# A change to a kernel

A Trainium2 kernel in raw Bass. Each change is traced through the code before it is run; then its result is given, and at the end why.

## The inputs

The reference program's inputs, by name, type and shape:

~~~text
x: float32 [4, 512, 256]
cond_1024: float32 [4, 256]
L0_cond_adaln_mamba_w: float32 [256, 768]
L0_cond_adaln_mamba_b: float32 [768]
L0_cond_adaln_mlp_w: float32 [256, 768]
L0_cond_adaln_mlp_b: float32 [768]
L0_cond_mlp_w1: float32 [256, 512]
L0_cond_mlp_w2: float32 [256, 512]
L0_cond_mlp_w3: float32 [512, 256]
L0_cond_fwd_in_w: float32 [256, 1024]
L0_cond_fwd_xproj_w: float32 [512, 640]
L0_cond_fwd_dt_bias: float32 [512]
L0_cond_fwd_A_log: float32 [512, 64]
L0_cond_fwd_D: float32 [512]
L0_cond_fwd_out_w: float32 [512, 256]
L0_cond_bwd_in_w: float32 [256, 1024]
L0_cond_bwd_xproj_w: float32 [512, 640]
L0_cond_bwd_dt_bias: float32 [512]
L0_cond_bwd_A_log: float32 [512, 64]
L0_cond_bwd_D: float32 [512]
L0_cond_bwd_out_w: float32 [512, 256]
L1_cond_mat_qkv_w: float32 [768, 256]
L1_cond_q_bias: float32 [256]
L1_cond_v_bias: float32 [256]
L1_cond_scale_mul: float32 [1, 16, 1, 1]
L1_cond_proj_w: float32 [256, 256]
L1_cond_proj_b: float32 [256]
L1_cond_ada_w: float32 [1536, 256]
L1_cond_ada_b: float32 [1536]
L1_cond_fc1_w: float32 [1024, 256]
L1_cond_fc1_b: float32 [1024]
L1_cond_fc2_w: float32 [256, 1024]
L1_cond_fc2_b: float32 [256]
~~~

## The kernel

This version passes the check below. Parts that the changes do not touch are left out, as marked.

~~~python
from contextlib import ExitStack
import concourse.bass as bass
from concourse import mybir
F32 = mybir.dt.float32
BF16 = mybir.dt.bfloat16
ALU = mybir.AluOpType
ACT = mybir.ActivationFunctionType
AX = mybir.AxisListType
P = 128
B = 4
L = 512
D = 256
DI = 512
NS = 64
HID = 512
FF = 1024
H = 16
HD = D // H
TT = L // P
KD = D // P
KI = DI // P
KH = HID // P
KF = FF // P
LANE = 32
HG = P // LANE
NG = H // HG
STEPS = TT * NG
VW = HD + 1
PARTS = 3
QUAD = 32
RING = 4
CREDIT = RING + 1
EPS_MAMBA = 1e-5
EPS_LN = 1e-6
EPS_NORM = 1e-12
MAX_SCALE_MUL = 4.605170185988092
SHIFT, SCALE = 0, 1
GATE_MAMBA, GATE_MLP, GAMMA1, GAMMA2 = range(4)
Q_BIAS, V_BIAS, PROJ_B, FC2_B = range(4)
INPUTS = {
# ... lines 41 to 62 left out
def build(nc, inp, out):
    ctx = ExitStack()
    with ctx:
        def sb(name, shape, dtype=F32):
            return ctx.enter_context(nc.sbuf_tensor(name, shape, dtype))
        def sem(name):
            return ctx.enter_context(nc.semaphore(name))
        ident = sb("ident", [P, P])
# ... lines 71 to 80 left out
        xproj_w0 = sb("xproj_w0", [P, KI, DI + 2 * NS])
        xproj_w1 = sb("xproj_w1", [P, KI, DI + 2 * NS])
        xproj_w = [xproj_w0, xproj_w1]
        w12 = xproj_w0[:].rearrange("p k n -> p (k n)")[:, 0:2 * KD * HID].rearrange("p (w k n) -> p w k n", w=2, k=KD)
        dt_b = sb("dt_b", [P, 2, KI])
# ... lines 86 to 101 left out
        x_ssm = sb("x_ssm", [P, TT, D])
        x_mlp = sb("x_mlp", [P, TT, D])
# ... lines 104 to 110 left out
        x_norm = sb("x_norm", [P, TT, D])
        h_t = sb("h_t", [P, KD, L])
        xs = sb("xs", [P, KI, L])
        silu_z = sb("silu_z", [P, KI, L])
        dt = sb("dt", [P, KI, L])
        dtx = sb("dtx", [P, KI, L])
        bc_rest = sb("bc_rest", [P, L])
        bc_parts = sb("bc_parts", [P, PARTS, L], BF16)
        bc_stack = sb("bc_stack", [PARTS * QUAD, P // QUAD, L], BF16)
        y_gated = sb("y_gated", [P, 2, KI, L])
        scan_in = sb("scan_in", [P, 2 * RING, L])
        decay = scan_in[:, 0:RING, :]
        inflow = scan_in[:, RING:2 * RING, :]
        state = sb("state", [P, RING, L])
        c_rows = sb("c_rows", [P, 2, L])
        log_part = state
        readout = xs
        mod_w = y_gated[:, :, :, :].rearrange("p a k l -> p (a k l)").rearrange("p (k i w d) -> p k i w d", k=KD, i=4, w=2)
        gate_w = log_part[:, :, :].rearrange("p k l -> p (k l)").rearrange("p (k g d) -> p k g d", k=KD, g=4)
        gate_b = c_rows[:, :, :].rearrange("p a (g d) -> p (a g) d", d=D)
        gated = x_norm
        qk = xs[:, :, :]
        qk_sq = silu_z[:, :, :]
        v_ones = sb("v_ones", [P, TT, H, VW])
        qk_pad = scan_in[:, :, :].rearrange("p r l -> p (r l)").rearrange("p (t g c) -> p t g c", t=TT, g=2 * NG)
        norm_sq = sb("norm_sq", [P, TT, 2 * H])
        norm = sb("norm", [P, TT, 2 * H])
# ... lines 138 to 152 left out
        banks = [ctx.enter_context(nc.psum_tensor(f"bank{i}", [P, 512], F32)) for i in range(8)]
# ... lines 154 to 157 left out
        w12_loaded = sem("w12_loaded")
# ... lines 159 to 161 left out
        out_stored = sem("out_stored")
# ... lines 163 to 188 left out
        xproj_mm = sem("xproj_mm")
        dt_relu = sem("dt_relu")
        dt_abs = sem("dt_abs")
        dt_exp = sem("dt_exp")
        dt_log = sem("dt_log")
        dt_ready = sem("dt_ready")
        dtx_ready = sem("dtx_ready")
        bc_ready = sem("bc_ready")
        bc_stacked = sem("bc_stacked")
        bc_spread = sem("bc_spread")
        c_copied = sem("c_copied")
        decay_ready = sem("decay_ready")
        inflow_ready = sem("inflow_ready")
        scanned = sem("scanned")
        read_out = sem("read_out")
# ... lines 204 to 238 left out
        FIRST = ["cond", "mod_w", "mod_b", "gate_w", "gate_b"]
        SSM = ["in_w1", "xproj_w1", "dt_b", "a_log", "d_skip", "out_w"]
        REST = ["w3", "qkv_w", "row_b", "scale_mul", "proj_w", "fc1_b", "fc2_w"]
# ... lines 242 to 244 left out
        ROWS = ("gate_b", "row_b", "scale_mul")
        def load(eng, name, signal):
            if name[-1] in "01":
                src = inp[name[:-1]][int(name[-1])]
            else:
                src = inp[name].partition_broadcast(P) if name in ROWS else inp[name]
            if name == "scale_mul":
                src = inp[name][0, :].partition_broadcast(P)
            eng.dma_start(home[name], src).then_inc(signal, 16)
        RES = 4
# ... lines 255 to 259 left out
        def _(sp):
            sp.sem_inc(out_stored, 16)
            for name in FIRST:
                load(sp, name, first_loaded)
            sp.dma_start(x_in[:], x_rows[0]).then_inc(x_loaded, 16)
            load(sp, "in_w0", in0_loaded)
            load(sp, "xproj_w0", xproj0_loaded)
            for name in SSM:
                load(sp, name, ssm_loaded)
            for name in REST:
                load(sp, name, rest_loaded)
            def stack(n):
                sp.wait_ge(bc_ready, (n + 1) * 5)
                for q in range(P // QUAD):
                    for part in range(PARTS):
                        sp.dma_start(bc_stack[part * QUAD:(part + 1) * QUAD, q, :],
                                     bc_parts[q * QUAD:(q + 1) * QUAD, part, :]).then_inc(bc_stacked, 16)
            def turns(b, last):
                stack(b * 2)
                sp.wait_ge(xproj_mm, b * 2 * (KI + 1) + KI + 1)
                load(sp, "w12", w12_loaded)
                sp.dma_start(fc1_w[:], inp["fc1_w"]).then_inc(fc1_loaded, 16)
                stack(b * 2 + 1)
                if not last:
                    sp.wait_ge(res_ready, (b * RES + 1) * 2)
                    sp.dma_start(x_in[:], x_rows[b + 1]).then_inc(x_loaded, 16)
                    sp.wait_ge(mlp_mm, (b + 1) * 2 * KH)
                    load(sp, "xproj_w0", xproj0_loaded)
                    sp.wait_ge(fc1_mm, (b + 1) * KF)
                    load(sp, "in_w0", in0_loaded)
                sp.wait_ge(res_ready, (b * RES + RES) * 2)
                sp.dma_start(out_rows[b], x_out[:]).then_inc(out_stored, 16)
            with sp.Fori(0, B - 1) as b:
                turns(b, False)
            turns(B - 1, True)
            sp.wait_ge(out_stored, 16 * (B + 1))
        @block.gpsimd
        def _(pool):
            pool.memset(ident[:], 0.0).then_inc(ident_zero, 1)
            pool.memset(v_ones[:], 1.0).then_inc(ones_ready, 1)
            pool.wait_ge(ident_zero, 1)
            pool.affine_select(out=ident[:], in_=ident[:], compare_op=ALU.not_equal, fill=1.0, base=0,
                               pattern=[[-1, P]], channel_multiplier=1).then_inc(ident_ready, 1)
            pool.wait_ge(ident_ready, 1)
            for q in range(PARTS):
                rows = slice(q * QUAD, (q + 1) * QUAD)
                pool.tensor_copy(row_pick[rows, :], ident[rows, rows]).then_inc(ident_ready, 1)
                pool.wait_ge(ident_ready, 2 + q)
            pool.wait_ge(ssm_loaded, 16 * len(SSM))
            for d in range(2):
                for k in range(KI):
                    pool.tensor_scalar(d_diag[:, d, k, :], ident[:], d_skip[:, d, k:k + 1], None,
                                       ALU.mult).then_inc(diag_ready, 1)
            pool.sem_inc(read_out, CREDIT)
            with pool.Fori(0, B) as b:
                for d in range(2):
                    n = b * 2 + d
                    for k in range(KI):
                        pool.wait_ge(dt_ready, n * KI + k + 1)
                        pool.tensor_tensor(dtx[:, k, :], dt[:, k, :], xs[:, k, :], ALU.mult).then_inc(dtx_ready, 1)
                    pool.wait_ge(dtx_ready, (n + 1) * KI)
                    pool.sem_inc(wait_over, 1)
                    with pool.Fori(0, NS // 2) as i:
                        for j in range(2):
                            row = n * NS + i * 2 + j
                            pool.wait_ge(c_copied, row + 1 + 2)
                            for k in range(KI):
                                pool.wait_ge(scanned, row * KI + k + 1 + CREDIT)
                                pool.wait_ge(summed, (n + row) * KI + k + 1)
                                pool.tensor_tensor(readout[:, k, :], state[:, k, :], c_rows[:, j, :],
                                                   ALU.mult).then_inc(read_out, 1)
                pool.wait_ge(y_ready, (b + 1) * 2 * KI)
                pool.sem_inc(wait_over, 1)
                pool.memset(qk_pad[:], 0.0).then_inc(pads_ready, 1)
                for t in range(TT):
                    pool.wait_ge(qk_ready, b * TT + t + 1)
                    pool.tensor_tensor(qk_sq[:, t, :], qk[:, t, :], qk[:, t, :], ALU.mult).then_inc(sq_ready, 1)
        @block.scalar
        def _(act):
            act.wait_ge(first_loaded, 16 * len(FIRST))
            act.activation(silu_cond[:], cond[:], ACT.Silu).then_inc(cond_ready, 1)
            act.wait_ge(ssm_loaded, 16 * len(SSM))
            act.activation(a_exp[:], a_log[:], ACT.Exp).then_inc(a_exp_done, 1)
            act.wait_ge(cap_ready, 1)
            act.activation(q_scale[:], scale_cap[:], ACT.Exp).then_inc(q_scale_ready, 1)
            def ln(b, i):
                n = b * 4 + i
                act.wait_ge(ln_var, n + 1)
                act.activation(std[:], var_eps[:], ACT.Sqrt).then_inc(ln_std, 1)
                act.wait_ge(ln_turned, n + 1)
                act.activation(h_t[:, 1, :], banks[1][:], ACT.Identity, bias=mod[:, i, SHIFT, 1, bass.ds(b, 1)],
                               scale=mod[:, i, SCALE, 1, bass.ds(b, 1)]).then_inc(ln_ready, 1)
            act.sem_inc(c_copied, 2)
            act.wait_ge(mod_ready, 2)
            act.wait_ge(gate_ready, 4 * B)
            act.wait_ge(a_ready, 1)
            a_pairs = a_neg[:].rearrange("p d k (j i) -> p d k j i", j=2)
            with act.Fori(0, B) as b:
                ln(b, 0)
                for d in range(2):
                    n = b * 2 + d
                    for m in range(2 * KI):
                        act.wait_ge(in_mm, n * 2 * KI + m + 1)
                        to = xs[:, m, :] if m < KI else silu_z[:, m - KI, :]
                        act.activation(to, banks[m][:], ACT.Silu).then_inc(in_ready, 1)
                    for k in range(KI):
                        act.wait_ge(dt_relu, n * KI + k + 1)
                        act.activation(log_part[:, k, :], banks[k][:], ACT.Abs,
                                       bias=dt_b[:, d, k:k + 1]).then_inc(dt_abs, 1)
                    act.wait_ge(dt_abs, (n + 1) * KI)
                    act.activation(log_part[:], log_part[:], ACT.Exp, scale=-1.0).then_inc(dt_exp, 1)
                    act.wait_ge(dt_exp, n + 1)
                    act.activation(log_part[:], log_part[:], ACT.Ln, bias=1.0).then_inc(dt_log, 1)
                    act.wait_ge(dt_ready, (n + 1) * KI)
                    with act.Fori(0, NS // 2) as i:
                        for j in range(2):
                            row = n * NS + i * 2 + j
                            act.wait_ge(bc_spread, row + 1)
                            act.wait_ge(read_out, (row - 1) * KI + CREDIT)
                            act.activation(c_rows[:, j, :], banks[2 + j][:], ACT.Copy).then_inc(c_copied, 1)
                            for k in range(KI):
                                act.wait_ge(scanned, row * KI + k + 1 + CREDIT - RING)
                                act.activation(decay[:, k, :], dt[:, k, :], ACT.Exp,
                                               scale=a_pairs[:, d, k, j, bass.ds(i, 1)]).then_inc(decay_ready, 1)
                ln(b, 1)
                for m in range(KH):
# ... lines 386 to 390 left out
                for i in range(0, 2 * NG, 2):
                    act.wait_ge(qk_turned, b * 2 * NG + i + 1)
                    to = q_t[:, i, :] if i < NG else k_t[:, i - NG, :]
                    act.activation(to, banks[i][:], ACT.Copy).then_inc(qk_t_ready, 1)
                for u in range(STEPS):
                    n = b * STEPS + u
                    act.wait_ge(neg_ready, n + 1)
                    for i in range(HG):
                        act.activation(probs[:, i, :], banks[i][:], ACT.Exp,
                                       bias=neg_max[:, u % 2, i:i + 1]).then_inc(probs_ready, 1)
                    for i in range(0, HG, 2):
                        act.wait_ge(probs_turned, n * HG + i + 1)
                        act.activation(probs_t[:, i, :], banks[4 + i % 3][:], ACT.Copy).then_inc(probs_t_even, 1)
                act.wait_ge(o_turned, b + 1)
                act.activation(o_t[:, 1, :], banks[1][:], ACT.Copy).then_inc(o_t_ready, 1)
                ln(b, 3)
                for m in range(KF):
                    act.wait_ge(fc1_mm, b * KF + m + 1)
                    act.activation(gelu_h[:, m, :], banks[m][:], ACT.Gelu, bias=fc1_b[:, m:m + 1]).then_inc(fc1_ready, 1)
        @block.tensor
        def _(pe):
            pe.wait_ge(ident_ready, 1 + PARTS)
            pe.wait_ge(first_loaded, 16 * len(FIRST))
            pe.wait_ge(cond_ready, 1)
            for i in range(4):
                c = cond if i < 2 else silu_cond
                for w in range(2):
                    for f in range(KD):
                        at = ((i * 2 + w) * KD + f) * B
                        for kc in range(KD):
                            last = pe.matmul(banks[0][:, at:at + B], mod_w[:, kc, i, w, f * P:(f + 1) * P], c[:, kc, :],
# ... lines 422 to 436 left out
            pe.wait_ge(diag_ready, 2 * KI)
            def ln(b, i):
                n = b * 4 + i
                for t in range(TT):
                    pe.wait_ge(ln_norm, n * TT + t + 1)
                    for f in range(KD):
                        last = pe.transpose(banks[f][:, t * P:(t + 1) * P], x_norm[:, t, f * P:(f + 1) * P], ident[:])
                last.then_inc(ln_turned, 1)
                pe.wait_ge(ln_ready, (n + 1) * KD)
            def spread(n, i, j):
                row = n * NS + i * 2 + j
                pe.wait_ge(inflow_ready, (row - 1) * KI + CREDIT)
                pe.wait_ge(c_copied, row + 1)
                pick = row_pick[:, bass.ds(i, 1)].to_broadcast([PARTS * QUAD, P])
                for c in range(2):
                    last = pe.matmul(banks[2 * c + j][:], pick, bc_stack[:, c * NS // QUAD + j, :], start=True, stop=True)
                last.then_inc(bc_spread, 1)
            def sums(n, s, channels):
                row = n * NS + s
                for k in channels:
                    pe.wait_ge(read_out, row * KI + k + 1 + CREDIT)
                    pe.matmul(banks[4 + k][:], ident[:], readout[:, k, :], start=False, stop=True,
                              skip_group_check=True).then_inc(summed, 1)
            def residual_rows(lhs, rhs, steps):
                for t in range(TT):
                    for c in range(steps):
                        last = pe.matmul(banks[t // 2][:, (t % 2) * D:(t % 2 + 1) * D], lhs(c, t), rhs(c),
                                         start=(c == 0), stop=(c == steps - 1))
                    if t % 2:
                        last.then_inc(res_mm, 1)
            with pe.Fori(0, B) as b:
                ln(b, 0)
                for d in range(2):
# ... lines 470 to 475 left out
                    for m in range(2 * KI):
                        for kc in range(KD):
                            last = pe.matmul(banks[m][:], in_w[d][:, kc, m * P:(m + 1) * P], h_t[:, kc, :],
                                             start=(kc == 0), stop=(kc == KD - 1))
                        last.then_inc(in_mm, 1)
                    pe.wait_ge(in_ready, (n + 1) * 2 * KI)
                    for m in range(KI + 1):
                        for kc in range(KI):
                            last = pe.matmul(banks[m][:], xproj_w[d][:, kc, m * P:(m + 1) * P], xs[:, kc, :],
                                             start=(kc == 0), stop=(kc == KI - 1))
                        last.then_inc(xproj_mm, 1)
                    pe.wait_ge(bc_stacked, (n + 1) * 16 * PARTS * P // QUAD)
                    pe.wait_ge(dt_abs, (n + 1) * KI)
                    pe.wait_ge(dt_relu, (n + 1) * KI)
                    for k in range(KI):
                        pe.matmul(banks[4 + k][:], d_diag[:, d, k, :], xs[:, k, :], start=True,
                                  stop=True).then_inc(summed, 1)
                    spread(n, 0, 0)
                    spread(n, 0, 1)
                    with pe.Fori(0, NS // 2 - 1) as i:
                        for j in range(2):
                            sums(n, i * 2 + j, range(KI - 1))
                            spread(n, i + 1, j)
                            sums(n, i * 2 + j, range(KI - 1, KI))
                    for j in range(2):
                        sums(n, NS - 2 + j, range(KI))
                pe.wait_ge(y_ready, (b + 1) * 2 * KI)
                residual_rows(lambda c, t: y_gated[:, c // KI, c % KI, t * P:(t + 1) * P],
                              lambda c: out_w[:, c // KI, c % KI, :], 2 * KI)
                ln(b, 1)
                pe.wait_ge(rest_loaded, 16 * len(REST))
                pe.wait_ge(w12_loaded, 16 * (b + 1))
# ... lines 508 to 530 left out
                pe.wait_ge(qk_t_ready, (b + 1) * 2 * NG)
                def scores(t, g):
                    n = b * STEPS + t * NG + g
                    if t or g:
                        pe.wait_ge(probs_ready, n * HG)
                    for i in range(HG):
                        a = slice(i * LANE, i * LANE + HD)
                        last = pe.matmul(banks[i][:], q_t[a, g, t * P:(t + 1) * P], k_t[a, g, :], start=True, stop=True)
                    last.then_inc(scores_mm, 1)
                def turn(t, g):
                    n = b * STEPS + t * NG + g
                    for i in range(HG):
                        pe.wait_ge(probs_ready, n * HG + i + 1)
                        if i == 3:
                            pe.wait_ge(probs_t_even, n * 2 + 1)
                        for kt in range(TT):
                            last = pe.transpose(banks[4 + i % 3][:, kt * P:(kt + 1) * P],
                                                probs[:, i, kt * P:(kt + 1) * P], ident[:])
                        last.then_inc(probs_turned, 1)
                def weigh(t, g):
                    n = b * STEPS + t * NG + g
                    pe.wait_ge(probs_t_even, (n + 1) * 2)
                    pe.wait_ge(probs_t_odd, (n + 1) * 2)
                    if t or g:
                        pe.wait_ge(o_ready, n)
                    for i in range(HG):
                        for kt in range(TT):
                            last = pe.matmul(banks[7][:, i * VW:(i + 1) * VW], probs_t[:, i, kt * P:(kt + 1) * P],
                                             v_ones[:, kt, g * HG + i, :], start=(kt == 0), stop=(kt == TT - 1))
                    last.then_inc(pv_mm, 1)
# ... lines 561 to 584 left out
        def _(dve):
            dve.wait_ge(first_loaded, 16 * len(FIRST))
            dve.wait_ge(mod_mm, 1)
            dve.tensor_tensor(mod[:].rearrange("p i w f b -> p (i w f) b"),
                              banks[0][:, 0:16 * B].rearrange("p (g b) -> p g b", b=B),
                              mod_b[:].rearrange("p i w f -> p (i w f)").unsqueeze(2).to_broadcast([P, 16, B]),
                              ALU.add).then_inc(mod_sum, 1)
            dve.wait_ge(mod_sum, 1)
            one_plus = mod[:, :, SCALE, :, :].rearrange("p i f b -> p i (f b)")
            dve.tensor_scalar(one_plus, one_plus, 1.0, None, ALU.add).then_inc(mod_ready, 2)
            for b in range(B):
                for g in range(4):
                    u = b * 4 + g
                    dve.wait_ge(gate_mm, u + 1)
                    dve.tensor_tensor(gate[:, b, g, :], banks[1 + u % 4][:, 0:D], gate_b[:, g, :],
                                      ALU.add).then_inc(gate_ready, 1)
            dve.wait_ge(a_exp_done, 1)
            dve.tensor_scalar(a_neg[:], a_exp[:], -1.0, None, ALU.mult).then_inc(a_ready, 1)
            dve.wait_ge(rest_loaded, 16 * len(REST))
            dve.tensor_scalar(scale_cap[:], scale_mul[:], MAX_SCALE_MUL, None, ALU.min).then_inc(cap_ready, 1)
            dve.wait_ge(gate_ready, 4 * B)
            dve.wait_ge(mod_ready, 2)
            dve.wait_ge(ones_ready, 1)
            dve.wait_ge(q_scale_ready, 1)
            dve.sem_inc(inflow_ready, CREDIT)
            dve.sem_inc(scanned, CREDIT)
            def ln(b, i, x, eps):
                n = b * 4 + i
                if i:
                    dve.wait_ge(res_ready, (b * RES + i) * 2)
                for t in range(TT):
                    dve.bn_stats(stats[:, t, :], x[:, t, :]).then_inc(ln_stat, 1)
                dve.wait_ge(ln_stat, (n + 1) * TT)
                dve.sem_inc(wait_over, 1)
                for t in range(TT):
                    dve.bn_aggr(mean_var[:, t, :], stats[:, t, :]).then_inc(ln_aggr, 1)
                dve.wait_ge(ln_aggr, (n + 1) * TT)
                dve.tensor_scalar(var_eps[:], mean_var[:, :, 1], eps, None, ALU.add).then_inc(ln_var, 1)
                dve.wait_ge(ln_std, n + 1)
                dve.reciprocal(rstd[:], std[:]).then_inc(ln_rstd, 1)
                dve.wait_ge(ln_rstd, n + 1)
                for t in range(TT):
                    dve.tensor_scalar(x_norm[:, t, :], x[:, t, :], mean_var[:, t, 0:1], rstd[:, t:t + 1],
                                      ALU.subtract, ALU.mult).then_inc(ln_norm, 1)
                dve.wait_ge(ln_turned, n + 1)
                dve.tensor_scalar(h_t[:, 0, :], banks[0][:], mod[:, i, SCALE, 0, bass.ds(b, 1)], mod[:, i, SHIFT, 0, bass.ds(b, 1)],
                                  ALU.mult, ALU.add).then_inc(ln_ready, 1)
            def residual(b, i, g, bias=None):
                for p in range(2):
                    n = (b * RES + i) * 2 + p
# ... lines 635 to 637 left out
                    if bias is not None:
                        dve.tensor_tensor(biased[:, tiles, :], src, row_b[:, bias:bias + 1, :].to_broadcast([P, 2, D]),
                                          ALU.add).then_inc(res_biased, 1)
                        dve.wait_ge(res_biased, b * 4 + (2 if i == 3 else 0) + p + 1)
                        src = biased[:, tiles, :]
                    dve.tensor_tensor(gated[:, tiles, :], src, gate[:, b, g, :].unsqueeze(1).to_broadcast([P, 2, D]),
                                      ALU.mult).then_inc(res_gated, 1)
                    dve.wait_ge(res_gated, n + 1)
                    dve.tensor_tensor(x_of[i + 1][:, tiles, :], x_of[i][:, tiles, :], gated[:, tiles, :],
                                      ALU.add).then_inc(res_ready, 1)
            with dve.Fori(0, B) as b:
                dve.wait_ge(x_loaded, (b + 1) * 16)
                ln(b, 0, x_in, EPS_MAMBA)
                for d in range(2):
                    n = b * 2 + d
                    for k in range(KI):
                        dve.wait_ge(xproj_mm, n * (KI + 1) + k + 1)
                        dve.tensor_scalar(dt[:, k, :], banks[k][:], dt_b[:, d, k:k + 1], 0.0,
                                          ALU.add, ALU.max).then_inc(dt_relu, 1)
                    dve.wait_ge(xproj_mm, (n + 1) * (KI + 1))
                    dve.tensor_copy(bc_parts[:, 0, :], banks[KI][:]).then_inc(bc_ready, 1)
                    dve.wait_ge(bc_ready, n * 5 + 1)
                    dve.tensor_tensor(bc_rest[:], banks[KI][:], bc_parts[:, 0, :], ALU.subtract).then_inc(bc_ready, 1)
                    dve.wait_ge(bc_ready, n * 5 + 2)
                    dve.tensor_copy(bc_parts[:, 1, :], bc_rest[:]).then_inc(bc_ready, 1)
                    dve.wait_ge(bc_ready, n * 5 + 3)
                    dve.tensor_tensor(bc_rest[:], bc_rest[:], bc_parts[:, 1, :], ALU.subtract).then_inc(bc_ready, 1)
                    dve.wait_ge(bc_ready, n * 5 + 4)
                    dve.tensor_copy(bc_parts[:, 2, :], bc_rest[:]).then_inc(bc_ready, 1)
                    dve.wait_ge(dt_log, n + 1)
                    dve.wait_ge(dt_relu, (n + 1) * KI)
                    for k in range(KI):
                        dve.tensor_tensor(dt[:, k, :], dt[:, k, :], log_part[:, k, :], ALU.add).then_inc(dt_ready, 1)
                    dve.wait_ge(dtx_ready, (n + 1) * KI)
                    dve.sem_inc(wait_over, 1)
                    time = slice(None, None, -1) if d else slice(None)
                    def inflow_of(row, j, k):
                        dve.tensor_tensor(inflow[:, k, :], dtx[:, k, :], banks[j][:], ALU.mult).then_inc(inflow_ready, 1)
                    def scan(row, k):
                        unit = row * KI + k
                        dve.wait_ge(decay_ready, unit + 1)
                        dve.wait_ge(inflow_ready, unit + 1 + CREDIT)
                        dve.wait_ge(read_out, unit + 1 + CREDIT - RING)
                        dve.tensor_tensor_scan(state[:, k, time], decay[:, k, time], inflow[:, k, time], 0.0,
                                               ALU.mult, ALU.add).then_inc(scanned, 1)
                    with dve.Fori(0, NS // 2) as i:
                        for j in range(2):
                            row = n * NS + i * 2 + j
                            dve.wait_ge(bc_spread, row + 1)
                            for k in range(KI):
                                dve.wait_ge(scanned, row * KI + k + 1 + CREDIT - RING)
                                inflow_of(row, j, k)
                                if k:
                                    scan(row, k - 1)
                            scan(row, KI - 1)
                    for k in range(KI):
                        dve.wait_ge(summed, ((n + 1) * (NS + 1) - 1) * KI + k + 1)
                        dve.tensor_tensor(y_gated[:, d, k, :], banks[4 + k][:], silu_z[:, k, :],
                                          ALU.mult).then_inc(y_ready, 1)
                residual(b, 0, GATE_MAMBA)
                ln(b, 1, x_ssm, EPS_MAMBA)
                dve.wait_ge(out_stored, 16 * (b + 1))
                for m in range(KH):
                    dve.wait_ge(mlp_silu, b * KH + m + 1)
                    dve.wait_ge(mlp_mm, (b * KH + m + 1) * 2)
                    dve.tensor_tensor(ab[:, m, :], banks[4 + m][:], silu_a[:, m, :], ALU.mult).then_inc(mlp_ready, 1)
                residual(b, 1, GATE_MLP)
                ln(b, 2, x_mlp, EPS_LN)
                for t in range(TT):
# ... lines 707 to 709 left out
                    dve.tensor_tensor(v_ones[:, t, :, 0:HD], banks[4 + t][:, 0:D].rearrange("p (h e) -> p h e", e=HD),
                                      row_b[:, V_BIAS, :].rearrange("p (h e) -> p h e", e=HD),
                                      ALU.add).then_inc(v_ready, 1)
                dve.wait_ge(sq_ready, (b + 1) * TT)
                dve.tensor_reduce(norm_sq[:], qk_sq.rearrange("p t (h e) -> p t h e", e=HD), AX.X,
                                  ALU.add).then_inc(norm_sq_ready, 1)
                dve.wait_ge(norm_ready, b + 1)
                dve.tensor_scalar(norm_max[:], norm[:], EPS_NORM, None, ALU.max).then_inc(norm_max_ready, 1)
                dve.wait_ge(norm_max_ready, b + 1)
                dve.reciprocal(norm_inv[:], norm_max[:]).then_inc(norm_inv_ready, 1)
                dve.wait_ge(norm_inv_ready, b + 1)
                dve.tensor_tensor(norm_inv[:, :, 0:H], norm_inv[:, :, 0:H],
                                  q_scale[:].unsqueeze(1).to_broadcast([P, TT, H]), ALU.mult).then_inc(q_inv_ready, 1)
                dve.wait_ge(q_inv_ready, b + 1)
                dve.wait_ge(pads_ready, b + 1)
                for t in range(TT):
                    pad = qk_pad[:, t, :, :].rearrange("p g (h e) -> p (g h) e", e=LANE)
                    dve.tensor_tensor(pad[:, :, 0:HD], qk[:, t, :].rearrange("p (h e) -> p h e", e=HD),
                                      norm_inv[:, t, :].unsqueeze(2).to_broadcast([P, 2 * H, HD]),
                                      ALU.mult).then_inc(qk_unit, 1)
                for i in range(1, 2 * NG, 2):
                    dve.wait_ge(qk_turned, b * 2 * NG + i + 1)
                    to = q_t[:, i, :] if i < NG else k_t[:, i - NG, :]
                    dve.tensor_copy(to, banks[i][:]).then_inc(qk_t_ready, 1)
                def maxima(u):
                    n = b * STEPS + u
                    dve.wait_ge(scores_mm, n + 1)
                    for i in range(HG):
                        last = dve.tensor_reduce(row_max[:, u % 2, i:i + 1], banks[i][:], AX.X, ALU.max)
                    last.then_inc(max_ready, 1)
                    dve.wait_ge(max_ready, n + 1)
                    dve.tensor_scalar(neg_max[:, u % 2, :], row_max[:, u % 2, :], -1.0, None, ALU.mult).then_inc(neg_ready, 1)
                def divide(u):
                    n = b * STEPS + u
                    t, g = u // NG, u % NG
                    o = banks[7][:, 0:HG * VW].rearrange("p (i e) -> p i e", e=VW)
                    dve.wait_ge(pv_mm, n + 1)
                    dve.reciprocal(sum_inv[:, u % 2, :], o[:, :, HD]).then_inc(sum_inv_ready, 1)
                    dve.wait_ge(sum_inv_ready, n + 1)
                    dve.tensor_tensor(o_rows[:, t, g * HG * HD:(g + 1) * HG * HD].rearrange("p (i e) -> p i e", e=HD),
                                      o[:, :, 0:HD], sum_inv[:, u % 2, :].unsqueeze(2).to_broadcast([P, HG, HD]),
                                      ALU.mult).then_inc(o_ready, 1)
# ... lines 752 to 764 left out
def kernel(**inputs):
# ... lines 766 to 769 left out
    def cut(w):
        return w.reshape(-1, P, *w.shape[1:]).swapaxes(0, 1)
    mamba_w, mlp_w, ada_w = a["L0_cond_adaln_mamba_w"], a["L0_cond_adaln_mlp_w"], a["L1_cond_ada_w"].T
    mamba_b, mlp_b, ada_b = a["L0_cond_adaln_mamba_b"], a["L0_cond_adaln_mlp_b"], a["L1_cond_ada_b"]
    def col(w, i):
        return w[..., i * D:(i + 1) * D]
# ... lines 776 to 781 left out
    def both(name):
        return np.stack([cut(a[f"L0_cond_{d}_{name}"]) for d in ("fwd", "bwd")], 1)
# ... lines 784 to 808 left out
    for name, shape in INPUTS.items():
        arrays[f"in_{name}"] = np.ascontiguousarray(laid[name]).reshape(shape)
        aps[name] = nc.dram_tensor(f"in_{name}", shape, F32, kind="ExternalInput").ap()
    out = nc.dram_tensor("out", [B, L, D], F32, kind="ExternalOutput").ap()
# ... lines 813 to 816 left out
~~~

## The check

Each version is built for the chip and then run in the instruction-level simulator with its race detector on. The run must end, and the outputs must be finite and agree with the reference within bounds. A version can fail by a data race, a semaphore race, a deadlock, NaN or inf, wrong values, a read of memory that it has not written, or a refusal by the build. The simulator fills memory that was never written with NaN and refuses most reads of bytes that still belong to an earlier tile. The race detector takes semaphore waits and drains, with what follows from them, as order. Queue order serves between TensorE's matmuls and transposes, except in the row-tile case below; on another engine it does not order a compute instruction's write after an earlier compute instruction's read, whatever the distance. It also counts as data races, when nothing orders them, two engines on one PSUM bank and 32-partition quadrant, reads included; two matmuls from different row tiles of one tiling mode into one bank and quadrant; and two Pool instructions in which different Q7 cores both read or both write the same 16 partitions, the cores being counted from each operand's start partition. A wait on an engine's compute instruction covers its earlier compute instructions. Most reads of SBUF or PSUM bytes last written under another tensor's name are refused, padding included.

## Change 1, to the kernel above

~~~diff
--- before.py
+++ after.py
@@ -30,6 +30,10 @@
 QUAD = 32
 RING = 4
 CREDIT = RING + 1
+KV = 2
+KA = KI - KV
+ORDER = list(range(KV, KI)) + list(range(KV))
+TURN_CREDIT = 2 * KA + 1
 EPS_MAMBA = 1e-5
 EPS_LN = 1e-6
 EPS_NORM = 1e-12
@@ -120,7 +124,7 @@
         y_gated = sb("y_gated", [P, 2, KI, L])
         scan_in = sb("scan_in", [P, 2 * RING, L])
         decay = scan_in[:, 0:RING, :]
-        inflow = scan_in[:, RING:2 * RING, :]
+        inflow = scan_in[:, RING:RING + KV, :]
         state = sb("state", [P, RING, L])
         c_rows = sb("c_rows", [P, 2, L])
         log_part = state
@@ -128,6 +132,9 @@
         mod_w = y_gated[:, :, :, :].rearrange("p a k l -> p (a k l)").rearrange("p (k i w d) -> p k i w d", k=KD, i=4, w=2)
         gate_w = log_part[:, :, :].rearrange("p k l -> p (k l)").rearrange("p (k g d) -> p k g d", k=KD, g=4)
         gate_b = c_rows[:, :, :].rearrange("p a (g d) -> p (a g) d", d=D)
+        b_tok = sb("b_tok", [P, TT, NS])
+        dtx_tok = x_norm
+        inflow_tok = [x_ssm, x_mlp]
         gated = x_norm
         qk = xs[:, :, :]
         qk_sq = silu_z[:, :, :]
@@ -194,6 +201,12 @@
         dt_ready = sem("dt_ready")
         dtx_ready = sem("dtx_ready")
         bc_ready = sem("bc_ready")
+        b_tok_mm = sem("b_tok_mm")
+        b_tok_ready = sem("b_tok_ready")
+        dtx_turned = sem("dtx_turned")
+        dtx_tok_ready = sem("dtx_tok_ready")
+        inflow_tok_ready = sem("inflow_tok_ready")
+        inflow_turned = sem("inflow_turned")
         bc_stacked = sem("bc_stacked")
         bc_spread = sem("bc_spread")
         c_copied = sem("c_copied")
@@ -276,7 +289,7 @@
                                      bc_parts[q * QUAD:(q + 1) * QUAD, part, :]).then_inc(bc_stacked, 16)
             def turns(b, last):
                 stack(b * 2)
-                sp.wait_ge(xproj_mm, b * 2 * (KI + 1) + KI + 1)
+                sp.wait_ge(b_tok_mm, b * 2 + 1)
                 load(sp, "w12", w12_loaded)
                 sp.dma_start(fc1_w[:], inp["fc1_w"]).then_inc(fc1_loaded, 16)
                 stack(b * 2 + 1)
@@ -314,15 +327,15 @@
             with pool.Fori(0, B) as b:
                 for d in range(2):
                     n = b * 2 + d
-                    for k in range(KI):
-                        pool.wait_ge(dt_ready, n * KI + k + 1)
+                    for u, k in enumerate(ORDER):
+                        pool.wait_ge(dt_ready, n * KI + u + 1)
                         pool.tensor_tensor(dtx[:, k, :], dt[:, k, :], xs[:, k, :], ALU.mult).then_inc(dtx_ready, 1)
                     pool.wait_ge(dtx_ready, (n + 1) * KI)
                     pool.sem_inc(wait_over, 1)
                     with pool.Fori(0, NS // 2) as i:
                         for j in range(2):
                             row = n * NS + i * 2 + j
-                            pool.wait_ge(c_copied, row + 1 + 2)
+                            pool.wait_ge(c_copied, row + 1 + 1)
                             for k in range(KI):
                                 pool.wait_ge(scanned, row * KI + k + 1 + CREDIT)
                                 pool.wait_ge(summed, (n + row) * KI + k + 1)
@@ -349,10 +362,11 @@
                 act.wait_ge(ln_turned, n + 1)
                 act.activation(h_t[:, 1, :], banks[1][:], ACT.Identity, bias=mod[:, i, SHIFT, 1, bass.ds(b, 1)],
                                scale=mod[:, i, SCALE, 1, bass.ds(b, 1)]).then_inc(ln_ready, 1)
-            act.sem_inc(c_copied, 2)
+            act.sem_inc(c_copied, 1)
             act.wait_ge(mod_ready, 2)
             act.wait_ge(gate_ready, 4 * B)
             act.wait_ge(a_ready, 1)
+            b_tok_pairs = b_tok[:].rearrange("p t (j i) -> p t j i", j=2)
             a_pairs = a_neg[:].rearrange("p d k (j i) -> p d k j i", j=2)
             with act.Fori(0, B) as b:
                 ln(b, 0)
@@ -362,21 +376,37 @@
                         act.wait_ge(in_mm, n * 2 * KI + m + 1)
                         to = xs[:, m, :] if m < KI else silu_z[:, m - KI, :]
                         act.activation(to, banks[m][:], ACT.Silu).then_inc(in_ready, 1)
-                    for k in range(KI):
-                        act.wait_ge(dt_relu, n * KI + k + 1)
+                    for u, k in enumerate(ORDER):
+                        at = n * KI + u + 1
+                        act.wait_ge(dt_relu, at)
                         act.activation(log_part[:, k, :], banks[k][:], ACT.Abs,
                                        bias=dt_b[:, d, k:k + 1]).then_inc(dt_abs, 1)
-                    act.wait_ge(dt_abs, (n + 1) * KI)
-                    act.activation(log_part[:], log_part[:], ACT.Exp, scale=-1.0).then_inc(dt_exp, 1)
-                    act.wait_ge(dt_exp, n + 1)
-                    act.activation(log_part[:], log_part[:], ACT.Ln, bias=1.0).then_inc(dt_log, 1)
+                        act.wait_ge(dt_abs, at)
+                        act.activation(log_part[:, k, :], log_part[:, k, :], ACT.Exp, scale=-1.0).then_inc(dt_exp, 1)
+                        act.wait_ge(dt_exp, at)
+                        act.activation(log_part[:, k, :], log_part[:, k, :], ACT.Ln, bias=1.0).then_inc(dt_log, 1)
+                    act.wait_ge(b_tok_mm, n + 1)
+                    act.activation(b_tok[:].rearrange("p t s -> p (t s)"), banks[KI + 1][:, 0:TT * NS],
+                                   ACT.Copy).then_inc(b_tok_ready, 1)
+                    act.wait_ge(dtx_turned, n + 1)
+                    for half in range(2):
+                        act.activation(dtx_tok[:, 2 * half:2 * half + 2, :].rearrange("p t d -> p (t d)"),
+                                       banks[2 + half][:], ACT.Copy).then_inc(dtx_tok_ready, 1)
+                    act.wait_ge(b_tok_ready, n + 1)
+                    act.wait_ge(dtx_tok_ready, (n + 1) * 2)
                     act.wait_ge(dt_ready, (n + 1) * KI)
+                    if d == 0:
+                        act.wait_ge(out_stored, 16 * (b + 1))
                     with act.Fori(0, NS // 2) as i:
                         for j in range(2):
                             row = n * NS + i * 2 + j
                             act.wait_ge(bc_spread, row + 1)
                             act.wait_ge(read_out, (row - 1) * KI + CREDIT)
-                            act.activation(c_rows[:, j, :], banks[2 + j][:], ACT.Copy).then_inc(c_copied, 1)
+                            act.activation(c_rows[:, j, :], banks[1][:], ACT.Copy).then_inc(c_copied, 1)
+                            act.wait_ge(inflow_turned, (row - 2) * KA + TURN_CREDIT)
+                            for t in range(TT):
+                                act.activation(inflow_tok[j][:, t, :], dtx_tok[:, t, :], ACT.Copy,
+                                               scale=b_tok_pairs[:, t, j, bass.ds(i, 1)]).then_inc(inflow_tok_ready, 1)
                             for k in range(KI):
                                 act.wait_ge(scanned, row * KI + k + 1 + CREDIT - RING)
                                 act.activation(decay[:, k, :], dt[:, k, :], ACT.Exp,
@@ -412,6 +442,7 @@
             pe.wait_ge(ident_ready, 1 + PARTS)
             pe.wait_ge(first_loaded, 16 * len(FIRST))
             pe.wait_ge(cond_ready, 1)
+            pe.sem_inc(inflow_turned, TURN_CREDIT)
             for i in range(4):
                 c = cond if i < 2 else silu_cond
                 for w in range(2):
@@ -445,18 +476,34 @@
                 pe.wait_ge(ln_ready, (n + 1) * KD)
             def spread(n, i, j):
                 row = n * NS + i * 2 + j
-                pe.wait_ge(inflow_ready, (row - 1) * KI + CREDIT)
+                pe.wait_ge(inflow_ready, row * KV + 1)
                 pe.wait_ge(c_copied, row + 1)
                 pick = row_pick[:, bass.ds(i, 1)].to_broadcast([PARTS * QUAD, P])
                 for c in range(2):
-                    last = pe.matmul(banks[2 * c + j][:], pick, bc_stack[:, c * NS // QUAD + j, :], start=True, stop=True)
+                    last = pe.matmul(banks[c][:], pick, bc_stack[:, c * NS // QUAD + j, :], start=True, stop=True)
                 last.then_inc(bc_spread, 1)
+            def turn_inflow(n, i, j, k):
+                row = n * NS + i * 2 + j
+                pe.wait_ge(inflow_tok_ready, (row + 1) * TT)
+                pe.wait_ge(scanned, (row - 1) * KI + k + 1 + CREDIT)
+                for t in range(TT):
+                    last = pe.transpose(banks[k][:, t * P:(t + 1) * P], inflow_tok[j][:, t, (k - KV) * P:(k - KV + 1) * P],
+                                        ident[:])
+                last.then_inc(inflow_turned, 1)
             def sums(n, s, channels):
                 row = n * NS + s
                 for k in channels:
                     pe.wait_ge(read_out, row * KI + k + 1 + CREDIT)
                     pe.matmul(banks[4 + k][:], ident[:], readout[:, k, :], start=False, stop=True,
                               skip_group_check=True).then_inc(summed, 1)
+            def row_step(n, i, j, then=None):
+                if then:
+                    spread(n, *then)
+                sums(n, i * 2 + j, range(KV))
+                for k in range(KV, KI):
+                    if then:
+                        turn_inflow(n, *then, k)
+                    sums(n, i * 2 + j, [k])
             def residual_rows(lhs, rhs, steps):
                 for t in range(TT):
                     for c in range(steps):
@@ -479,26 +526,37 @@
                                              start=(kc == 0), stop=(kc == KD - 1))
                         last.then_inc(in_mm, 1)
                     pe.wait_ge(in_ready, (n + 1) * 2 * KI)
-                    for m in range(KI + 1):
+                    for m in [KI] + ORDER:
                         for kc in range(KI):
                             last = pe.matmul(banks[m][:], xproj_w[d][:, kc, m * P:(m + 1) * P], xs[:, kc, :],
                                              start=(kc == 0), stop=(kc == KI - 1))
                         last.then_inc(xproj_mm, 1)
-                    pe.wait_ge(bc_stacked, (n + 1) * 16 * PARTS * P // QUAD)
+                    for t in range(TT):
+                        for kc in range(KI):
+                            last = pe.matmul(banks[KI + 1][:, t * NS:(t + 1) * NS], xs[:, kc, t * P:(t + 1) * P],
+                                             xproj_w[d][:, kc, DI:DI + NS], start=(kc == 0), stop=(kc == KI - 1))
+                    last.then_inc(b_tok_mm, 1)
+                    pe.wait_ge(dtx_ready, n * KI + KA)
                     pe.wait_ge(dt_abs, (n + 1) * KI)
-                    pe.wait_ge(dt_relu, (n + 1) * KI)
+                    for t in range(TT):
+                        for k in range(KV, KI):
+                            at = (t % 2) * D + (k - KV) * P
+                            last = pe.transpose(banks[2 + t // 2][:, at:at + P], dtx[:, k, t * P:(t + 1) * P], ident[:])
+                    last.then_inc(dtx_turned, 1)
+                    pe.wait_ge(bc_ready, (n + 1) * 5)
+                    pe.wait_ge(b_tok_ready, n + 1)
                     for k in range(KI):
                         pe.matmul(banks[4 + k][:], d_diag[:, d, k, :], xs[:, k, :], start=True,
                                   stop=True).then_inc(summed, 1)
+                    pe.wait_ge(bc_stacked, (n + 1) * 16 * PARTS * P // QUAD)
                     spread(n, 0, 0)
-                    spread(n, 0, 1)
+                    for k in range(KV, KI):
+                        turn_inflow(n, 0, 0, k)
                     with pe.Fori(0, NS // 2 - 1) as i:
-                        for j in range(2):
-                            sums(n, i * 2 + j, range(KI - 1))
-                            spread(n, i + 1, j)
-                            sums(n, i * 2 + j, range(KI - 1, KI))
-                    for j in range(2):
-                        sums(n, NS - 2 + j, range(KI))
+                        row_step(n, i, 0, (i, 1))
+                        row_step(n, i, 1, (i + 1, 0))
+                    row_step(n, NS // 2 - 1, 0, (NS // 2 - 1, 1))
+                    row_step(n, NS // 2 - 1, 1)
                 pe.wait_ge(y_ready, (b + 1) * 2 * KI)
                 residual_rows(lambda c, t: y_gated[:, c // KI, c % KI, t * P:(t + 1) * P],
                               lambda c: out_w[:, c // KI, c % KI, :], 2 * KI)
@@ -606,7 +664,7 @@
             dve.wait_ge(mod_ready, 2)
             dve.wait_ge(ones_ready, 1)
             dve.wait_ge(q_scale_ready, 1)
-            dve.sem_inc(inflow_ready, CREDIT)
+            dve.sem_inc(inflow_ready, 1)
             dve.sem_inc(scanned, CREDIT)
             def ln(b, i, x, eps):
                 n = b * 4 + i
@@ -645,16 +703,18 @@
                     dve.wait_ge(res_gated, n + 1)
                     dve.tensor_tensor(x_of[i + 1][:, tiles, :], x_of[i][:, tiles, :], gated[:, tiles, :],
                                       ALU.add).then_inc(res_ready, 1)
+            def add_log(n, u):
+                k = ORDER[u]
+                dve.wait_ge(dt_relu, n * KI + u + 1)
+                dve.wait_ge(dt_log, n * KI + u + 1)
+                dve.tensor_tensor(dt[:, k, :], dt[:, k, :], log_part[:, k, :], ALU.add).then_inc(dt_ready, 1)
             with dve.Fori(0, B) as b:
                 dve.wait_ge(x_loaded, (b + 1) * 16)
                 ln(b, 0, x_in, EPS_MAMBA)
                 for d in range(2):
                     n = b * 2 + d
-                    for k in range(KI):
-                        dve.wait_ge(xproj_mm, n * (KI + 1) + k + 1)
-                        dve.tensor_scalar(dt[:, k, :], banks[k][:], dt_b[:, d, k:k + 1], 0.0,
-                                          ALU.add, ALU.max).then_inc(dt_relu, 1)
-                    dve.wait_ge(xproj_mm, (n + 1) * (KI + 1))
+                    at = n * (KI + 1) + 1
+                    dve.wait_ge(xproj_mm, at)
                     dve.tensor_copy(bc_parts[:, 0, :], banks[KI][:]).then_inc(bc_ready, 1)
                     dve.wait_ge(bc_ready, n * 5 + 1)
                     dve.tensor_tensor(bc_rest[:], banks[KI][:], bc_parts[:, 0, :], ALU.subtract).then_inc(bc_ready, 1)
@@ -664,32 +724,37 @@
                     dve.tensor_tensor(bc_rest[:], bc_rest[:], bc_parts[:, 1, :], ALU.subtract).then_inc(bc_ready, 1)
                     dve.wait_ge(bc_ready, n * 5 + 4)
                     dve.tensor_copy(bc_parts[:, 2, :], bc_rest[:]).then_inc(bc_ready, 1)
-                    dve.wait_ge(dt_log, n + 1)
-                    dve.wait_ge(dt_relu, (n + 1) * KI)
-                    for k in range(KI):
-                        dve.tensor_tensor(dt[:, k, :], dt[:, k, :], log_part[:, k, :], ALU.add).then_inc(dt_ready, 1)
+                    for u, k in enumerate(ORDER):
+                        dve.wait_ge(xproj_mm, at + u + 1)
+                        dve.tensor_scalar(dt[:, k, :], banks[k][:], dt_b[:, d, k:k + 1], 0.0,
+                                          ALU.add, ALU.max).then_inc(dt_relu, 1)
+                        if u:
+                            add_log(n, u - 1)
+                    add_log(n, KI - 1)
                     dve.wait_ge(dtx_ready, (n + 1) * KI)
                     dve.sem_inc(wait_over, 1)
                     time = slice(None, None, -1) if d else slice(None)
-                    def inflow_of(row, j, k):
-                        dve.tensor_tensor(inflow[:, k, :], dtx[:, k, :], banks[j][:], ALU.mult).then_inc(inflow_ready, 1)
+                    def inflow_of(row, k):
+                        dve.wait_ge(scanned, (row - 1) * KI + k + 1 + CREDIT)
+                        dve.tensor_tensor(inflow[:, k, :], dtx[:, k, :], banks[0][:], ALU.mult).then_inc(inflow_ready, 1)
                     def scan(row, k):
-                        unit = row * KI + k
-                        dve.wait_ge(decay_ready, unit + 1)
-                        dve.wait_ge(inflow_ready, unit + 1 + CREDIT)
-                        dve.wait_ge(read_out, unit + 1 + CREDIT - RING)
-                        dve.tensor_tensor_scan(state[:, k, time], decay[:, k, time], inflow[:, k, time], 0.0,
+                        dve.wait_ge(decay_ready, row * KI + k + 1)
+                        if k < KV:
+                            dve.wait_ge(inflow_ready, row * KV + k + 1 + 1)
+                        else:
+                            dve.wait_ge(inflow_turned, row * KA + k - KV + 1 + TURN_CREDIT)
+                        dve.wait_ge(read_out, (row - 1) * KI + k + 1 + CREDIT)
+                        source = inflow[:, k, time] if k < KV else banks[k][:, time]
+                        dve.tensor_tensor_scan(state[:, k, time], decay[:, k, time], source, 0.0,
                                                ALU.mult, ALU.add).then_inc(scanned, 1)
                     with dve.Fori(0, NS // 2) as i:
                         for j in range(2):
                             row = n * NS + i * 2 + j
                             dve.wait_ge(bc_spread, row + 1)
+                            for k in range(KV):
+                                inflow_of(row, k)
                             for k in range(KI):
-                                dve.wait_ge(scanned, row * KI + k + 1 + CREDIT - RING)
-                                inflow_of(row, j, k)
-                                if k:
-                                    scan(row, k - 1)
-                            scan(row, KI - 1)
+                                scan(row, k)
                     for k in range(KI):
                         dve.wait_ge(summed, ((n + 1) * (NS + 1) - 1) * KI + k + 1)
                         dve.tensor_tensor(y_gated[:, d, k, :], banks[4 + k][:], silu_z[:, k, :],
~~~

### Trace

1. The diff, hunk by hunk.
 - Constants: KV=2, KA=2, ORDER=[2,3,0,1], TURN_CREDIT=5.
 - `inflow` shrinks to scan_in slots 4..5. New `b_tok` [P,4,64] takes 1 KiB per partition. `dtx_tok` aliases x_norm, `inflow_tok` aliases x_ssm and x_mlp. Six new semaphores.
 - SP: the w12 load waits on b_tok_mm instead of xproj_mm.
 - Pool: dtx in ORDER; c_copied offset 1.
 - ACT: per-channel Abs/Exp/Ln; copies of b_tok (bank 5) and dtx_tok (banks 2, 3); c_rows from bank 1; inflow_tok writes.
 - PE: xproj order [4,2,3,0,1], b_tok matmuls in bank 5, dtx transposes in banks 2, 3, `spread` in banks 0, 1, `turn_inflow` in banks 2, 3, `row_step`.
 - DVE: bc_parts first, then dt; scans of k≥2 read their inflow from PSUM.

2. Semaphore counts. inflow_ready now starts at 1 and gains KV=2 per row. `spread` for row r waits r*2+1, so all inflow of row r-1 is done and bank 0 is free. Row 0: 1, met by the credit. c_copied starts at 1; `spread` waits row+1, meaning row copies done, so bank 1 is free. Pool waits row+2, meaning copy `row` done. inflow_turned starts at 5: ACT row 0 waits -4+5=1, row 1 waits 3, row 2 waits 5; row 3 waits 7, which is two real increments (row 0 turned). The buffer for row 3 is j=1, last used by row 1. To reuse it, row 1 must be turned, which is 5+4=9 by total. The formula for row r is (r-2)*2+5: r=2 gives 5, r=3 gives 7.

3. That needs care: reuse at row 2 of the j=0 buffer needs row 0 turned, total 5+2=7, while the wait gives 5. Is it covered otherwise? Before it, ACT at row 2 waits bc_spread ≥ 3. `spread` of row 2 is issued on PE in row_step(n,0,1,(1,0)), after turn_inflow of row 1 in row_step(n,0,0,(0,1)), itself after turn_inflow of row 0. A wait on an engine's compute instruction covers its earlier compute instructions, and matmuls complete in program order as the Trainium skill (TensorE page) states. So bc_spread 3 covers the turns of rows 0 and 1. The weak constant closes there.

4. The scans' wait: row*2 + (k-2) + 1 + 5. Row 0, k=2: 6, the first real increment; k=3: 7. Last row of n, r=64n+63, k=3: 2r+7. Exact. `turn_inflow` row r waits scanned (r-1)*4+k+1+5, the scan of row r-1 channel k, so bank k is free. Row 0 of the first n: -4+3+5=4, met by the credit 5; row 0 of later n needs the previous n's last scan, already done.

5. Does the row loop deadlock? row_step(n,0,0,(0,1)): spread row 1 needs inflow_ready 3 (row 0's two, needing bc_spread 1) and c_copied 2 (row 0's copy). Then sums k=0,1 of row 0 need read_out, which needs scans 0, 1 of row 0 and c_copied; fine. turn_inflow row 1, k=2 needs inflow_tok_ready 8. ACT row 1 runs after row 0's decays; it waits bc_spread 2 (issued), read_out (row-1)*4+5 = 5 at row 1, the credit alone. At row 2 it waits 9, which is the four readouts of row 0. c_rows[j=0] reuse needs row 0's readouts: 5+4=9, right. Readouts of row 0 need scans of row 0, needing decays already issued. ACT decay row 1 waits scanned row*4+k+1+1: 4+k+2; k=0: 6, scan (0,0) done. Scan (0,0) needs turned only for k≥2, and row 0 was turned before the loop. No cycle. At the last step no `then`: sums only. Readout of row r, k waits summed (n+r)*4+k+1: for n=0, r=0, the d_diag matmul, since readout is xs. This is unchanged.

6. state reuse: scan (r,k) waits read_out (r-1)*4+k+1+5, the readout of row r-1. For r=64 (n=1) the state was also log_part, written by ACT after the n=0 row loop. ACT Abs into log_part[2] at n=1 waits dt_relu, DVE after y_gated, after summed, after read_out. Closed. DVE's scan write over log_part[k], read by DVE's own add_log: dtx_ready needs all dt_ready; closed.

7. Does readout overwrite xs while PE still reads xs in the b_tok matmuls and d_diag? The summed wait covers d_diag, issued later than b_tok matmuls. Pool's dtx reads xs, same engine's later write: the pool waits dtx_ready itself. ACT at n=1 writes xs after in_mm, on PE after the prior sums.

8. Bank conflicts in the xproj phase. Bank 4 (BC) is written first, DVE reads it for bc_parts. d_diag writes bank 4+k, that is banks 4..7; bank 4 guarded by bc_ready (n+1)*5, bank 5 by b_tok_ready. Banks 2, 3: relu by DVE and Abs by ACT are two engines on one bank; ACT waits dt_relu. PE's dtx transposes into banks 2, 3 wait dt_abs and dtx_ready n*4+2, which implies dt_ready and so relu. ACT copies b_tok bank 5 while DVE works on others. `spread` into banks 0, 1 before dt relu/abs finishes? dt_abs (n+1)*4 implies dt_relu of all, each Abs following its relu. Closed, as banks 0, 1 are ORDER's last. turn_inflow into banks 2, 3 for row 0 waits inflow_tok_ready, after ACT's dtx_tok copies. Next n: in_proj writes banks 0..7 with wait lines left out (470 to 475); the previous n's scans of banks 2, 3 precede y_ready, and PE must reach silu_z-type waits there. For b's second pass, ln(b,0) waits later work. For d=1, in_mm writes bank 0: old inflow read before all scans; PE's last sums wait read_out, which follow scans. Closed regardless of those lines.

9. bc_stack: its DMA for n+1 waits bc_ready; DVE writes bc_parts at n+1 after PE's new xproj, following the last spreads. The DMA reads of n complete before spread; DVE's overwrite waits xproj_mm, on PE after the bc_stacked wait. dt is written by DVE at n+1 after summed; ACT's decay reads of dt precede the scans, covered by decay_ready.

10. PE transposes with dtx: dtx overwritten by Pool at n+1 after dt_ready, which follows xproj. Closed. Does row 0's `inflow` in SBUF overlap qk_pad? qk_pad spans all slots; Pool's memset occurs after y_ready and now includes slots 6, 7 merely zeroed. Next b's DVE write comes after PE's reads upstream.

11. dtx_tok on x_norm: ACT writes after dtx_turned; x_norm last read by PE's ln transposes, ordered by PE. Then for n=1, overwritten after inflow reads; ACT same engine: the dtx_turned wait n+1 follows PE's waits on inflow_tok_ready of the last row. `gated` writes by DVE at residual follow scans, which follow turns, which follow ACT. b_tok likewise.

12. inflow_tok on x_ssm and x_mlp: is either live in the mamba phase? x_of is in left-out lines; residual 0 reads x_in and writes x_ssm, which is dead before. x_in is reloaded by SP after residual 0. x_mlp is written at residual 1. Previous-b readers by DVE are ordered by x_norm chains. `act.wait_ge(out_stored,16*(b+1))` at d=0 suggests x_out aliases one; out_stored starts at 16 and reaches 16*(b+1) after the store of b-1. Closed. DVE's residual writes follow the PE turns via scans. Does any read go under another tensor's name? x_ssm is its own name.

13. The w12 load over xproj_w0 waits b_tok_mm b*2+1: after both uses in d=0. For d=1 xproj_w1. Closed. `dt_exp` and `dt_log` are counted KI per n in both waiter and writer. The DVE scan with a PSUM source and SBUF decay has one PSUM input. GpSimd touches no PSUM. ACT scale is [P,1] SBUF: b_tok_pairs[:, t, j, i] selects s=j*32+i, matching a_pairs.

14. Values: xs (kc, t) as stationary gives [tokens, states] from columns DI..DI+NS, the B half. dtx_tok[t] holds D=256 = two channel blocks; bank 2+t//2 at (t%2)*256+(k-2)*128. The product transposed gives [channel, time]. For b_tok, columns t*64 in one bank are sequential complete groups. The b_tok_ready copy waits b_tok_mm. Deadlock in preamble: PE waits dtx_ready n*4+2, needing DVE add_log u=0,1, which need ACT's Ln u=1 and xproj; met. ACT's Abs of all channels precedes its b_tok copy.

15. Riskiest access: ACT's rewrite of inflow_tok[j] under a constant two too low, closed by `act.wait_ge(bc_spread, row + 1)` through PE's order. No fault is found; space grows 1 KiB and the total cannot be formed. A pass is forecast.

Verdict before the run: it passes the check (chance of passing: 77 in 100).

### Result

The version passed the check.

## Why change 1 passed

A near version failed with a data race:

~~~text
RaceCondition: Single-core race (core 0)
WRITE(xproj_w0) without proper synchronization with prior op READ(xproj_w0) which is PE instruction #117, but this WRITE is only synchronized with PE instructions through #108. The current op is SDMA packets on HWDGE queue of SP (qSPDynamicHW) engines 0,1,2,3,4,5,6,7,8,9,10,11,12,13,14,15 (#33 on engine 0).
Prior Instruction I-1592 :  PE Matmult out=[dt.float32@bank5_set+128:[[512, 128], [1, 64]]] in=[dt.float32@xproj_w0_set+512:[[2560, 128], [1, 64]], dt.float32@xs_set+256:[[2048, 128], [1, 128]]] start_tensor_calc=True stop_tensor_calc=False tile_size=(128, 128) tile_position=(0, 0) 
[cut]
~~~

From that version to this one:

~~~diff
--- before.py
+++ after.py
@@ -290,5 +290,5 @@
             def turns(b, last):
                 stack(b * 2)
-                sp.wait_ge(xproj_mm, b * 2 * (KI + 1) + KI + 1)
+                sp.wait_ge(b_tok_mm, b * 2 + 1)
                 load(sp, "w12", w12_loaded)
                 sp.dma_start(fc1_w[:], inp["fc1_w"]).then_inc(fc1_loaded, 16)
~~~

The easiest place to break is the reuse of `xproj_w0`. `w12` is a view of its first 2*KD*HID = 2048 of 2560 columns, and SP loads new weights there during each batch. The change adds a later reader: sixteen matmuls into `banks[KI + 1]` that take columns DI to DI + NS of `xproj_w[d]`, issued after the last `xproj_mm` increment.

The near version kept `sp.wait_ge(xproj_mm, b * 2 * (KI + 1) + KI + 1)`, which covers only the five older groups. Its message says the WRITE is synchronized with PE through #108 and conflicts with the READ by #117. That read is at offset 512 of `xproj_w0`, into bank 5, with `xs` offset 256, so t=2, kc=0: the ninth new matmul, nine after #108. The deciding rule is the message's: the write needs an order after that read.

The passing line `sp.wait_ge(b_tok_mm, b * 2 + 1)` gives it. `b_tok_mm` is raised once per direction, on the last matmul (t=3, kc=3), so 2b + 1 means direction 0 of batch b is done. Matmuls complete in program order (the Trainium skill, TensorE page), and a wait on an engine's compute instruction covers its earlier compute instructions, so all reads of `xproj_w0` precede the load. Direction 1 reads `xproj_w1`.

On a chip. No chip run of this version is shown, and a pass in the simulator leaves that open.

The trace in hindsight. The forecast was right. Step 13 decided it: it tied the w12 load to `b_tok_mm` at b*2+1, "after both uses in d=0", the very line the near version lacked, though step 15 named another access as riskiest.

False: step 8, "Closed regardless of those lines", for banks 4 to 7: DVE's `y_gated` reads follow the last `sums`, and any wait before `in_mm` at d=1 is in the left-out lines. Step 10, "slots 6, 7 merely zeroed": `qk_pad[:, 3]` is those two slots, and DVE writes `qk_unit` results there.

Step 12 rested on unprinted `x_of` and a guess about `x_out`. The pass shows that the checker found no fault at any of these, nor at the low `inflow_turned` constant that step 3 closed.

To carry over. When a change adds a later reader of a buffer that a DMA reloads under an alias, check that the reload is ordered after the last new reader, for example by a wait on a semaphore raised by that reader or by a later compute instruction of its engine, and not only by the count that closed the older reads.
